# A change to a kernel

A Trainium2 kernel in raw Bass. Each change is traced through the code before it is run; then its result is given, and at the end why.

## The inputs

From the reference program:

~~~python
kernel_name = 'mk_adaln_attn_ffn_d1_seqx_r8_4a5e8a'
~~~

The reference program's inputs, by name, type and shape:

~~~text
x: float32 [32, 32, 256]
cond_2048: float32 [32, 256]
L0_cond_W_ih: float32 [256, 768]
L0_cond_W_hh: float32 [256, 768]
L0_cond_b_ih: float32 [768]
L0_cond_b_hh: float32 [768]
L0_attn_W_delta: float32 [256, 128]
L0_attn_W_dt: float32 [128, 256]
L0_attn_b_dt: float32 [256]
L0_attn_W_B: float32 [256, 16]
L0_attn_W_C: float32 [256, 16]
L0_attn_A_log: float32 [256, 16]
L0_attn_D: float32 [256]
L0_cond2_W_emb: float32 [256, 512]
L0_cond2_b_emb: float32 [512]
L0_cond2_g_norm: float32 [256]
L0_cond2_W_qkv: float32 [256, 768]
L0_cond2_g_q: float32 [16]
L0_cond2_g_k: float32 [16]
L0_cond2_W_out: float32 [256, 256]
L0_ffn_w1: float32 [1024, 256]
L0_ffn_b1: float32 [1024]
L0_ffn_ln_g: float32 [1024]
L0_ffn_ln_b: float32 [1024]
L0_ffn_w2: float32 [256, 1024]
L0_ffn_b2: float32 [256]
~~~

## The kernel

This version passes the check below. Parts that the changes do not touch are left out, as marked.

~~~python
from contextlib import ExitStack
import concourse.bass as bass
from concourse import mybir
F32 = mybir.dt.float32
BF16 = mybir.dt.bfloat16
ALU = mybir.AluOpType
ACT = mybir.ActivationFunctionType
AX = mybir.AxisListType
P = 128
B = 32
T = 32
D = 256
Q = D // P
N = 16
R = 128
TC = 4
NBLK = T // TC
STEP = Q * B
BLK = TC * STEP
W = STEP * N
PAD = TC
HEADS = 16
DH = D // HEADS
F = 1024
FK = F // P
TILES = B * T // P
MAGIC = 1.5 * 2.0 ** 23
EPS_Q, EPS_F = 1e-6, 1e-5
LEAST = 1e-5
def count(i, per, more):
    return i * per + more
def build(nc, t_in, out):
    with ExitStack() as ctx:
        def sb(name, shape, dt=F32):
            return ctx.enter_context(nc.sbuf_tensor(name, shape, dt))
        def pb(name, shape, dt=F32):
            return ctx.enter_context(nc.psum_tensor(name, shape, dt))
        def sem(name):
            return ctx.enter_context(nc.semaphore(name))
# ... lines 40 to 48 left out
        w_out = sb("w_out", [P, Q, D])
        head_ones = sb("head_ones", [P, P])
        mean_ones = sb("mean_ones", [P, P])
        ident_b = sb("ident_b", [P, P], BF16)
        w1i = sb("w1i", [P, Q, F], BF16)
        w2i = sb("w2i", [P, FK, D], BF16)
        b1_all = sb("b1_all", [P, F])
# ... lines 56 to 62 left out
        w_scale = sb("w_scale", [P, 2])
# ... lines 64 to 91 left out
        decay = sb("decay", [P, 2, Q, N, 32])
# ... lines 93 to 98 left out
        banks = pb("banks", [P, 8, 512])
# ... lines 100 to 106 left out
        r1 = gi[:].rearrange("p t c -> p (t c)")
        sq = r1[:, 0:2048].rearrange("p (q c) -> p q c", q=Q)
        rstd = r1[:, 2048:3072]
        v_tok = r1[:, 3072:5120].rearrange("p (i c) -> p i c", i=TILES)
        oT = r1[:, 5120:5632].rearrange("p (k q c) -> p k q c", k=2, q=Q)
        pT = r1[:, 0:2048].rearrange("p (k c) -> p k c", k=4)
        h_act = r1.rearrange("p (i c) -> p i c", i=TILES)
        r2 = read[:].rearrange("p k t q n c -> p (k t q n c)")
        k_split = r2[:, 0:4096].rearrange("p (q e c) -> p q e c", q=Q, e=2)
        qT = r2[:, 4096:6144].rearrange("p (q c) -> p q c", q=Q)
        xn = r2[:, 6144:8192].rearrange("p (q c) -> p q c", q=Q)
        r3 = fed[:].rearrange("p t q n c -> p (t q n c)")
        rs = r3[:, 0:2048].rearrange("p (q c) -> p q c", q=Q)
        e_all = r3.rearrange("p (i c) -> p i c", i=TILES)
        z_tok = steps[:].rearrange("p k t q c -> p (k t q c)").rearrange("p (i c) -> p i c", i=TILES)
        unused = r2[:, 0:F]
# ... lines 123 to 126 left out
        xiT = w_hh[:].rearrange("p q j c -> p (q j c)")[:, 0:T * B].bitcast(BF16).rearrange("p (q c) -> p q c", q=Q)
        r4 = state[:].rearrange("p k q n c -> p (k q n c)")
        x_rnd = r4.rearrange("p (i c) -> p i c", i=TILES)
        x_int = w_ih[:].rearrange("p q c -> p (q c)")[:, 0:T * B].bitcast(BF16).rearrange("p (i c) -> p i c", i=TILES)
        mx = sb("mx", [P, TILES, HEADS])
        den = sb("den", [P, TILES, HEADS])
        st = sb("st", [P, 8, TILES])
# ... lines 134 to 136 left out
        half_m = sb("half_m", [P, TILES])
# ... lines 138 to 216 left out
        oT_ready = sem("oT_ready")
        z_psum = sem("z_psum")
        zc_ready = sem("zc_ready")
        zsq_ready = sem("zsq_ready")
        zmx_ready = sem("zmx_ready")
        c0 = sem("c0")
        c0p = sem("c0p")
        xr1 = sem("xr1")
        xr2 = sem("xr2")
        xt_psum = sem("xt_psum")
        xt_ready = sem("xt_ready")
        h_psum = sem("h_psum")
        hb_ready = sem("hb_ready")
        silu_ready = sem("silu_ready")
        gelu_ready = sem("gelu_ready")
# ... lines 232 to 256 left out
        LOADS_X = [(w_ih, "w_ih"), (cols, "cols")]
        LOADS = [(h_init, "h_init"), (ident, "ident"), (b_hn, "b_hn"), (w_hh, "w_hh"),
                 (w_delta, "w_delta"), (w_bc, "w_bc"), (w_dt, "w_dt"), (a_log, "a_log"), (eye, "eye")]
        LOADS_B = [(w_emb, "w_emb"), (mean_ones, "mean_ones"), (w_out, "w_out"),
                   (w_qkv, "w_qkv"), (head_ones, "head_ones")]
        PROJ = [(g, c0, cn) for c0, cn in ((0, 2 * TC * B), (256, 384), (640, 384)) for g in range(6)]
        AHEAD = 6
        PROJ_BANKS = ys + spare
        SUM_FROM = (0, 0, 3, 8, N)
        def projections(i, s):
            return range(AHEAD + 2 * s, AHEAD + 2 * s + 2) if i == 0 else range(AHEAD + 8 + s, AHEAD + 9 + s)
        DVE_TILES = ((0, 1), (4, 5))
        POOL_TILES = ((2, 3), (6, 7))
        def wait_normed(engine, i):
            half, n = i // 4, i % 2
            engine.wait_ge(yd_ready if i in DVE_TILES[half] else yp_ready, 2 * half + n + 1)
        @block.sync
        def _(sp):
# ... lines 275 to 289 left out
        B_IH, B_HH, B_DT, D_SKIP, B_EMB, G_NORM, G_Q, G_K, EVEN = 0, 6, 12, 14, 16, 20, 22, 23, 24
        ALL_B = 16 * (len(LOADS_B) + 4)
        @block.tensor
        def _(pe):
            def project(k):
                g, c0, cn = PROJ[k]
                bank = PROJ_BANKS[k % 4]
                if k == AHEAD:
                    pe.wait_ge(loaded_xr, 16)
                if k >= 4:
                    pe.wait_ge(gi_sb, k - 3)
                for q in range(Q):
                    mm = pe.matmul(bank[:, 0:cn], w_ih[:, q, g * P:(g + 1) * P], xT[:, q, c0:c0 + cn],
                                   start=(q == 0), stop=(q == Q - 1))
                mm.then_inc(gi_psum, 1)
# ... lines 305 to 323 left out
            def low_rank(i, par):
                bank = prep[1 - par]
                for q in range(Q):
                    pe.matmul(bank[:, 0:TC * 2 * N], w_bc[:, q, :], hs[:, 1 - par, :, q, :],
                              start=(q == 0), stop=(q == Q - 1))
                for q in range(Q):
                    mm = pe.matmul(bank[:, 384:512], w_delta[:, q, :], hs[:, 1 - par, :, q, :],
                                   start=(q == 0), stop=(q == Q - 1))
                mm.then_inc(low_psum, 1)
            def step_size(i, par):
                bank = prep[1 - par]
                pe.wait_ge(low_ready, count(i, 1, 0))
                pe.wait_ge(bc_ready, count(i, 1, 0))
                for q in range(Q):
                    mm = pe.matmul(bank[:, 128:384].rearrange("p (t q b) -> p t q b", t=TC, q=Q)[:, :, q, :],
                                   w_dt[:, q * P:(q + 1) * P], low[:], start=True, stop=True)
                mm.then_inc(v_psum, 1)
            def sum_states(i, par, s):
                bank = ys[1 - par]
                if s == 1:
                    pe.wait_ge(read_ready, count(i, 1, -1))
                    pe.wait_ge(read_pool, count(i, 3, -3))
                for n in range(SUM_FROM[s], SUM_FROM[s + 1]):
                    mm = pe.matmul(bank[:, 0:BLK], ident[:],
                                   read[:, 1 - par, :, :, n, :].rearrange("p t q c -> p (t q) c"),
                                   start=(n == 0), stop=(n == N - 1))
                if s == TC - 1:
                    mm.then_inc(y_done, 1)
            def decay_rates(i, par, s):
                if s == 0:
                    pe.wait_ge(steps_ready, count(i, 4, -4))
                for q in range(Q):
                    pe.wait_ge(decay_ready, count(i, Q * TC, Q * s + q + 1 - 2 * Q * TC))
                    pe.matmul(spare[q][:], steps[:, par, s, q, :], rates[:, q].rearrange("p n c -> p (n c)"),
                              start=True, stop=True).then_inc(da_ready, 1)
            def modulation():
                pe.wait_ge(loaded_b, ALL_B)
                for c in range(2 * Q):
                    for q in range(Q):
                        pe.matmul(prep[1][:, c * B:(c + 1) * B], w_emb[:, q, c * P:(c + 1) * P], h_init[:, q, :],
                                  start=(q == 0), stop=(q == Q - 1))
                pe.wait_ge(wsum_ready, 4)
                for half in range(2):
                    mm = pe.matmul(prep[1][:, 4 * B:4 * B + 2], mean_ones[:], w_sum[:, half], start=(half == 0),
                                   stop=(half == 1))
                mm.then_inc(emb_psum, 1)
# ... lines 370 to 437 left out
            def logits(i):
                if i == 0:
                    pe.wait_ge(qk_ready, 6)
                elif i == 1:
                    pe.wait_ge(v_ready, TILES)
                else:
                    pe.wait_ge(sub_ready, i - 1)
                for half in range(Q):
                    for g in range(4):
                        for r in range(4):
                            c = i * P + 32 * r
                            mm = pe.matmul(banks[32 * r:32 * r + 32, 4 * (i % 2) + g, 64 * half:64 * half + 64],
                                           qT[32 * g:32 * g + 32, half, c:c + 32],
                                           k_split[32 * g:32 * g + 32, half, :, c:c + 32], start=True, stop=True)
                mm.then_inc(s_psum, 1)
            def values(i):
                if i == 0:
                    pe.wait_ge(sub_ready, TILES)
                if i >= 2:
                    pe.wait_ge(zc_ready, i - 1)
                pe.wait_ge(pT_ready, i + 1)
                p_of = pT[:, i % 4].rearrange("p (g h c) -> p g h c", g=4, h=Q)
                for half in range(Q):
                    for r in range(4):
                        for g in range(4):
                            f = half * P + 32 * g
                            mm = pe.matmul(banks[32 * g:32 * g + 32, 4 * (i % 2) + r, 64 * half:64 * half + 64],
                                           v_tok[32 * r:32 * r + 32, i, f:f + 32],
                                           p_of[32 * r:32 * r + 32, g, half, :], start=True, stop=True)
                mm.then_inc(pv_psum, 1)
            def project_out(i):
                pe.wait_ge(oT_ready, i + 1)
                for q in range(Q):
                    mm = pe.matmul(banks[:, 4 * (i % 2), 256:512], oT[:, i % 2, q, :], w_out[:, q, :],
                                   start=(q == 0), stop=(q == Q - 1))
                mm.then_inc(z_psum, 1)
            for i in range(TILES):
                logits(i)
            for i in range(TILES):
                values(i)
                if i >= 1:
                    project_out(i - 1)
            project_out(TILES - 1)
            def turn_x(i):
                if i % 4 == 0:
                    pe.wait_ge(xr2, i // 4 + 1)
                if i >= 2:
                    pe.wait_ge(xt_ready, i - 1)
                at = banks[:, 2 + i % 2, 0:P].bitcast(BF16)
                for q in range(Q):
                    mm = pe.transpose(at[:, q * P:(q + 1) * P], x_int[:, i, q * P:(q + 1) * P], ident_b[:])
                mm.then_inc(xt_psum, 1)
            turn_x(0)
            for i in range(TILES):
                if i + 1 < TILES:
                    turn_x(i + 1)
                pe.wait_ge(xt_ready, i + 1)
                if i >= 2:
                    pe.wait_ge(hb_ready, i - 1)
                for n in range(2):
                    for q in range(Q):
                        mm = pe.matmul(banks[:, 4 + 2 * (i % 2) + n], xiT[:, q, i * P:(i + 1) * P],
                                       w1i[:, q, n * 512:(n + 1) * 512], start=(q == 0), stop=(q == Q - 1))
                mm.then_inc(h_psum, 1)
            def turn_h(i):
                pe.wait_ge(yq2, i + 1)
                if i >= 2:
                    pe.wait_ge(yt_ready, i - 1)
                at = banks[:, i % 2].bitcast(BF16)
                for j in range(FK):
                    mm = pe.transpose(at[:, j * P:(j + 1) * P], y_int[:, i % 4, j * P:(j + 1) * P], ident_b[:])
                mm.then_inc(yt_psum, 1)
            def second_layer(i):
                pe.wait_ge(yt_ready, i + 1)
                if i >= 2:
                    pe.wait_ge(out_ready, i - 1)
                for j in range(FK):
                    mm = pe.matmul(banks[:, 2 + i % 2, 0:D], yiT[:, i % 4, j, :], w2i[:, j, :],
                                   start=(j == 0), stop=(j == FK - 1))
                mm.then_inc(o_psum, 1)
# ... lines 518 to 523 left out
        def _(act):
            def project(k):
                g, c0, cn = PROJ[k]
                act.wait_ge(gi_psum, k + 1)
                if k >= 4:
                    act.wait_ge(gi_g, k - 3)
                act.activation(giT[:, k % 4, 0:cn], PROJ_BANKS[k % 4][:, 0:cn], ACT.Identity,
                               bias=b_rzn[:, g:g + 1]).then_inc(gi_sb, 1)
# ... lines 532 to 537 left out
            def weight_sum(k):
                w, half = k // 2, k % 2
                if k == 0:
                    act.wait_ge(loaded_w, 16)
                else:
                    act.wait_ge(wsum_ready, k)
                act.activation(unused_abs, w_raw[:, w, half * 1024:(half + 1) * 1024], ACT.Abs,
                               accum_out=w_sum[:, half, w:w + 1]).then_inc(wsum_ready, 1)
            def gru_rz(i, s):
                act.wait_ge(gates_ready, count(i, TC, s + 1))
                act.activation(rz[:], gates[s % 2][:, 0:4 * B], ACT.Tanh, scale=0.5).then_inc(rz_ready, 1)
            def gru_n(i, s):
                act.wait_ge(npre_ready, count(i, TC, s + 1))
                act.activation(n_gate[:], n_pre[:], ACT.Tanh).then_inc(n_ready, 1)
            def exp_decay(i, s):
                for q in range(Q):
                    act.wait_ge(da_ready, count(i, Q * TC, Q * s + q + 1 - 2 * Q * TC))
                    if q == 0:
                        act.wait_ge(kept_ready, count(i, TC, s + 1 - 2 * TC))
                    act.activation(decay[:, s % 2, q].rearrange("p n c -> p (n c)"), spare[q][:], ACT.Exp,
                                   scale=-1.0).then_inc(decay_ready, 1)
            def copy_low(i, par):
                act.wait_ge(low_psum, count(i, 1, 0))
                act.activation(low[:], prep[1 - par][:, 384:512], ACT.Copy).then_inc(low_ready, 1)
                for q in range(Q):
                    to = x2T[:, q, :, bass.ds(i * TC + (PAD - TC), TC)].rearrange("p b t -> p t b")
                    act.activation(to, hs[:, 1 - par, :, q, :], ACT.Copy,
                                   scale=cols[:, D_SKIP + q:D_SKIP + q + 1]).then_inc(dh_ready, 1)
            def soft_exp(i, par):
                act.wait_ge(v_psum, count(i, 1, 0))
                for q in range(Q):
                    act.activation(sp_e[:, :, q, :],
                                   prep[1 - par][:, 128:384].rearrange("p (t q b) -> p t q b", t=TC, q=Q)[:, :, q, :],
                                   ACT.Exp, bias=cols[:, B_DT + q:B_DT + q + 1]).then_inc(spe_ready, 1)
            def soft_log(i, par):
                act.wait_ge(spm_ready, count(i, 1, 0))
                act.activation(sp_l[:], sp_e[:], ACT.Ln, bias=1.0).then_inc(spl_ready, 1)
            def spread_steps(i, par):
                act.wait_ge(delta_ready, count(i, 2, 0))
                if isinstance(i, int) and i == 1:
                    act.wait_ge(zeroed, 2)
                for j in range(4):
                    act.activation(steps[32 * j:32 * j + 32, 1 - par, :, :, 32 * j:32 * j + 32].rearrange("p t q b -> p (t q) b"),
                                   deltaT[32 * j:32 * j + 32].rearrange("p t q b -> p (t q) b"), ACT.Copy).then_inc(steps_ready, 1)
# ... lines 582 to 611 left out
            for q in range(Q):
                act.wait_ge(x2c_ready, q + 1)
                act.activation(sq[:, q], x2[:, q], ACT.Square).then_inc(sq_ready, 1)
            act.wait_ge(ssq_psum, 2)
            act.activation(rstd, banks[:, 0:2].rearrange("p k c -> p (k c)"), ACT.Ln, bias=EPS_Q).then_inc(ln_ready, 1)
            act.wait_ge(ln_ready, 1)
            act.activation(rstd, rstd, ACT.Exp, scale=-0.5).then_inc(rstd_ready, 1)
            for c in range(2):
                for half in range(Q):
                    act.wait_ge(qk_psum, 2 * c + half + 1)
                    act.activation(sq[:, half], banks[:, 2 * half:2 * half + 2].rearrange("p k c -> p (k c)"),
                                   ACT.Square).then_inc(qksq_ready, 1)
                if c == 1:
                    act.wait_ge(qk_ready, 2)
# ... lines 626 to 632 left out
            for i in range(TILES):
                act.wait_ge(v_psum2, i + 1)
                act.activation(v_tok[:, i], banks[:, 4 + i % 2, 0:D], ACT.Copy).then_inc(v_ready, 1)
            for i in range(TILES):
                act.wait_ge(sub_ready, i + 1)
                act.activation(e_all[:, i], e_all[:, i], ACT.Exp).then_inc(exp_ready, 1)
            def even_heads(i):
                act.wait_ge(pv_psum, i + 1)
                o_of = banks[:, 4 * (i % 2):4 * (i % 2) + 4, 0:128].rearrange("p r (h e c) -> p h e r c", h=Q, e=2)
                if i >= 2:
                    act.wait_ge(z_psum, i - 1)
                for half in range(Q):
                    act.activation(oT[:, i % 2, half].rearrange("p (r c) -> p r c", r=4), o_of[:, half, 0], ACT.Copy,
                                   scale=cols[:, EVEN:EVEN + 1]).then_inc(oe_ready, 1)
            def take_z(i):
                act.wait_ge(z_psum, i + 1)
                act.activation(z_tok[:, i], banks[:, 4 * (i % 2), 256:512], ACT.Copy).then_inc(zc_ready, 1)
                act.wait_ge(zc_ready, i + 1)
                if i >= 1:
                    act.wait_ge(zsq_ready, i)
                act.activation(x_rnd[:, 0], z_tok[:, i], ACT.Square, accum_out=st[:, 0, i:i + 1]).then_inc(zsq_ready, 1)
            for i in range(TILES):
                even_heads(i)
                if i >= 1:
                    take_z(i - 1)
            take_z(TILES - 1)
            for i in range(TILES):
                act.wait_ge(xt_psum, i + 1)
                act.activation(xiT[:, :, i * P:(i + 1) * P], banks[:, 2 + i % 2, 0:P].bitcast(BF16).rearrange("p (q c) -> p q c", q=Q),
                               ACT.Copy).then_inc(xt_ready, 1)
            HALF = TILES // 2
            for tiles in (range(HALF), range(HALF, TILES)):
                for i in tiles:
                    act.wait_ge(hb_ready, i + 1)
                    act.activation(h_act[:, i], h_act[:, i], ACT.Silu).then_inc(silu_ready, 1)
                for i in tiles:
                    act.wait_ge(silu_ready, i + 1)
                    act.activation(h_act[:, i], h_act[:, i], ACT.Gelu).then_inc(gelu_ready, 1)
            def square(pair):
                for i in (2 * pair, 2 * pair + 1):
                    wait_normed(act, i)
                    if i >= 1:
                        act.wait_ge(ysq_ready, i)
                    act.activation(unused, h_act[:, i], ACT.Square, accum_out=st2[:, 3, i:i + 1]).then_inc(ysq_ready, 1)
            def scale_round(pair):
                act.wait_ge(ysc_ready, pair + 1)
                act.wait_ge(ymx_ready, 2 * pair + 2)
                for i in (2 * pair, 2 * pair + 1):
                    act.activation(h_act[:, i], h_act[:, i], ACT.Identity, scale=st2[:, 7, i:i + 1],
                                   bias=MAGIC).then_inc(yr_ready, 1)
            def copy_turned(pair):
                for i in (2 * pair, 2 * pair + 1):
                    act.wait_ge(yt_psum, i + 1)
                    act.activation(yiT[:, i % 4].rearrange("p j c -> p (j c)"), banks[:, i % 2].bitcast(BF16), ACT.Copy).then_inc(yt_ready, 1)
            for step, pair in ((square, 0), (square, 1), (scale_round, 0), (square, 2), (scale_round, 1), (copy_turned, 0),
                               (copy_turned, 1), (scale_round, 2), (square, 3), (copy_turned, 2), (scale_round, 3),
# ... lines 689 to 691 left out
        def _(dve):
            dve.wait_ge(loaded_x, 48)
            dve.tensor_tensor(b_rzn[:, 0:4], cols[:, B_IH:B_IH + 4], cols[:, B_HH:B_HH + 4], ALU.add).then_inc(bias_ready, 1)
            dve.tensor_copy(b_rzn[:, 4:6], cols[:, B_IH + 4:B_IH + 6]).then_inc(bias_ready, 1)
            def project(k):
                g, c0, cn = PROJ[k]
                dve.wait_ge(gi_sb, k + 1)
                at = (g if g < 4 else g + 2) * B
                dve.transpose(gi[:, c0 // B:(c0 + cn) // B, at:at + B],
                              giT[:, k % 4, 0:cn].rearrange("p (t b) -> p t b", b=B)).then_inc(gi_g, 1)
# ... lines 702 to 732 left out
            def over_n(tile, s):
                return tile[:, s, :].rearrange("p (q c) -> p q c", q=Q).unsqueeze(2).broadcast_to([P, Q, N, 32])
            def states_of(par, s, which):
                at = 2 * N * s + N * which
                return bc[:, par, at:at + N].unsqueeze(1).broadcast_to([P, Q, N]).unsqueeze(3).broadcast_to([P, Q, N, 32])
            def feed(i, par, s):
                if s == 0:
                    dve.wait_ge(ug_ready, count(i, 1, -1))
                    dve.wait_ge(bc_ready, count(i, 1, -1))
                dve.wait_ge(state_ready, count(i, TC, s + 1 - 2 * TC))
                dve.tensor_tensor(fed[:, s], over_n(u_g[:, par], s), states_of(par, s, 0), ALU.mult).then_inc(fed_ready, 1)
            def keep(i, par, s):
                dve.wait_ge(decay_ready, count(i, Q * TC, Q * s + 2 * Q - 2 * Q * TC))
                dve.wait_ge(state_ready, count(i, TC, s - TC))
                dve.tensor_tensor(kept[:], decay[:, s % 2], state[:, (s + 1) % 2], ALU.mult).then_inc(kept_ready, 1)
            def read_out(i, par, s):
                dve.wait_ge(state_ready, count(i, TC, s + 1 - TC))
                dve.tensor_tensor(read[:, par, s], state[:, s % 2], states_of(par, s, 1), ALU.mult).then_inc(read_ready, 1)
            def turn_y(i, par):
                dve.wait_ge(y_done, count(i, 1, -1))
                dve.wait_ge(x2_ready, count(i, 1, -1))
                dve.transpose(yT[:].rearrange("p t q b -> p (t q b)"), ys[1 - par][:, 0:BLK]).then_inc(yT_ready, 1)
                dve.wait_ge(yT_ready, count(i, 1, -1))
                dve.wait_ge(dh_ready, count(i, 2, -4))
                to = x2T[:, :, :, bass.ds(i * TC + (PAD - 3 * TC), TC)].rearrange("p q b t -> p (q b) t")
                dve.tensor_tensor(to, yT[:].rearrange("p t q b -> p (q b) t"), to, ALU.add).then_inc(x2_ready, 1)
            def make_rates():
                dve.wait_ge(a_ready_s, 1)
                for q in range(Q):
                    dve.tensor_tensor(rates[:, q], a_pos[:, q].unsqueeze(2).broadcast_to([P, N, 32]),
                                      eye[:].unsqueeze(1).broadcast_to([P, N, 32]), ALU.mult).then_inc(rates_ready, 1)
# ... lines 764 to 877 left out
            def less_max(i):
                s_of = banks[:, 4 * (i % 2):4 * (i % 2) + 4, 0:128].rearrange("p g (h c) -> p g h c", c=32)
                dve.wait_ge(s_psum, i + 1)
                dve.tensor_reduce(mx[:, i].rearrange("p (g h) -> p g h", g=4), s_of, AX.X, ALU.max).then_inc(mx_ready, 1)
                dve.wait_ge(mx_ready, i + 1)
                dve.tensor_tensor(e_all[:, i].rearrange("p (g h c) -> p g h c", g=4, c=32), s_of,
                                  mx[:, i].rearrange("p (g h) -> p g h", g=4).unsqueeze(3).broadcast_to([P, 4, 4, 32]),
                                  ALU.subtract).then_inc(sub_ready, 1)
            def invert_sums(i):
                dve.wait_ge(exp_ready, i + 1)
                dve.tensor_reduce(den[:, i], e_all[:, i].rearrange("p (h c) -> p h c", c=32), AX.X, ALU.add).then_inc(den_ready, 1)
                dve.wait_ge(den_ready, i + 1)
                dve.reciprocal(den[:, i], den[:, i]).then_inc(inv_ready, 1)
            def turn_probs(i):
                dve.wait_ge(p_ready, i + 1)
                if i >= 4:
                    dve.wait_ge(pv_psum, i - 3)
                dve.transpose(pT[:, i % 4], e_all[:, i]).then_inc(pT_ready, 1)
            def odd_heads(i):
                dve.wait_ge(oe_ready, 2 * i + 2)
                o_of = banks[:, 4 * (i % 2):4 * (i % 2) + 4, 0:128].rearrange("p r (h e c) -> p h e r c", h=Q, e=2)
                for half in range(Q):
                    to = oT[:, i % 2, half].rearrange("p (r c) -> p r c", r=4)
                    last = dve.scalar_tensor_tensor(to, o_of[:, half, 1], cols[:, EVEN + 1:EVEN + 2], to, ALU.mult, ALU.add)
                last.then_inc(oT_ready, 1)
            def largest_z(i):
                dve.wait_ge(zc_ready, i + 1)
                dve.tensor_reduce(st[:, 1, i:i + 1], z_tok[:, i], AX.X, ALU.max, apply_absolute_value=True).then_inc(zmx_ready, 1)
            AFTER = 2
            for i in range(TILES):
# ... lines 908 to 911 left out
                    turn_probs(i - 2 * AFTER)
            for i in range(TILES - AFTER, TILES):
                invert_sums(i)
            for i in range(TILES):
                if i + TILES - 2 * AFTER < TILES:
                    turn_probs(i + TILES - 2 * AFTER)
                odd_heads(i)
                if i >= 1:
                    largest_z(i - 1)
            largest_z(TILES - 1)
            dve.wait_ge(zsq_ready, TILES)
            dve.wait_ge(zmx_ready, TILES)
            dve.tensor_scalar(st[:, 2], st[:, 0], 1.0 / D, EPS_F, ALU.mult, ALU.add).then_inc(c0, 1)
            dve.wait_ge(c0p, 1)
            dve.tensor_tensor(st[:, 4], st[:, 1], st[:, 3], ALU.mult).then_inc(c0, 1)
            dve.wait_ge(c0, 2)
            dve.tensor_scalar(st[:, 4], st[:, 4], LEAST, None, ALU.max).then_inc(c0, 1)
            dve.wait_ge(c0, 3)
            dve.reciprocal(st[:, 5], st[:, 4]).then_inc(c0, 1)
            dve.tensor_scalar(st[:, 6], st[:, 4], 1.0 / 127.0, w_scale[:, 0:1], ALU.mult, ALU.mult).then_inc(c0, 1)
            dve.wait_ge(c0, 5)
            dve.scalar_tensor_tensor(st[:, 7], st[:, 5], 127.0, st[:, 3], ALU.mult, ALU.mult).then_inc(c0, 1)
            dve.wait_ge(c0, 6)
            for i in range(TILES):
                dve.tensor_scalar(x_rnd[:, i], z_tok[:, i], st[:, 7, i:i + 1], MAGIC, ALU.mult, ALU.add).then_inc(xr1, 1)
                if i % 4 == 3:
                    dve.wait_ge(xr1, i + 1)
                    dve.tensor_scalar(x_int[:, i - 3:i + 1], x_rnd[:, i - 3:i + 1], -MAGIC, None, ALU.add).then_inc(xr2, 1)
            for i in range(TILES):
                dve.wait_ge(h_psum, i + 1)
                k = 4 + 2 * (i % 2)
                dve.scalar_tensor_tensor(h_act[:, i], banks[:, k:k + 2].rearrange("p k c -> p (k c)"), st[:, 6, i:i + 1],
                                         b1_all[:], ALU.mult, ALU.add).then_inc(hb_ready, 1)
            def two(k, pair):
                return st2[:, k, 2 * pair:2 * pair + 2]
            def moments(half):
                tiles = range(half * TILES // 2, (half + 1) * TILES // 2)
                for i in tiles:
                    dve.wait_ge(gelu_ready, i + 1)
                    for n in range(2):
                        dve.bn_stats(bn[:, i, n], h_act[:, i, n * 512:(n + 1) * 512]).then_inc(bn_ready, 1)
                for i in tiles:
                    dve.wait_ge(bn_ready, 2 * i + 2)
                    dve.bn_aggr(mv[:, i], bn[:, i].rearrange("p n c -> p (n c)")).then_inc(mv_ready, 1)
                dve.wait_ge(mv_ready, tiles[-1] + 1)
                dve.tensor_scalar(st2[:, 0, tiles[0]:tiles[-1] + 1], mv[:, tiles[0]:tiles[-1] + 1, 1], EPS_F, None,
                                  ALU.add).then_inc(var_ready, 1)
            def normalise_for_pool(half):
                dve.wait_ge(rv_ready, half + 1)
                for i in POOL_TILES[half]:
                    dve.tensor_scalar(h_act[:, i], h_act[:, i], mv[:, i, 0:1], st2[:, 1, i:i + 1], ALU.subtract,
                                      ALU.mult).then_inc(xh_ready, 1)
            def normalise(half):
                for k, i in enumerate(DVE_TILES[half]):
                    dve.scalar_tensor_tensor(h_act[:, i], h_act[:, i], mv[:, i, 0:1], ln_g_all[:], ALU.subtract,
                                             ALU.mult).then_inc(yg_ready, 1)
                for k, i in enumerate(DVE_TILES[half]):
                    dve.wait_ge(yg_ready, 2 * half + k + 1)
                    dve.scalar_tensor_tensor(h_act[:, i], h_act[:, i], st2[:, 1, i:i + 1], ln_b_all[:], ALU.mult,
                                             ALU.add).then_inc(yd_ready, 1)
            def largest(pair):
                for i in (2 * pair, 2 * pair + 1):
                    wait_normed(dve, i)
                    dve.tensor_reduce(st2[:, 4, i:i + 1], h_act[:, i], AX.X, ALU.max, apply_absolute_value=True).then_inc(ymx_ready, 1)
            def mean_square(pair):
                dve.wait_ge(ysq_ready, 2 * pair + 2)
                dve.tensor_scalar(two(3, pair), two(3, pair), 1.0 / F, EPS_F, ALU.mult, ALU.add).then_inc(ms_ready, 1)
            def token_scales(pair):
                dve.wait_ge(rm_ready, pair + 1)
                dve.wait_ge(ymx_ready, 2 * pair + 2)
                dve.tensor_tensor(two(4, pair), two(4, pair), two(5, pair), ALU.mult).then_inc(yq1, 1)
                dve.wait_ge(yq1, 4 * pair + 1)
                dve.tensor_scalar(two(4, pair), two(4, pair), LEAST, None, ALU.max).then_inc(yq1, 1)
                dve.wait_ge(yq1, 4 * pair + 2)
                dve.reciprocal(two(7, pair), two(4, pair)).then_inc(yq1, 1)
                dve.tensor_scalar(two(6, pair), two(4, pair), 1.0 / 127.0, w_scale[:, 1:2], ALU.mult, ALU.mult).then_inc(yq1, 1)
                dve.wait_ge(yq1, 4 * pair + 4)
                dve.scalar_tensor_tensor(two(7, pair), two(7, pair), 127.0, two(5, pair), ALU.mult, ALU.mult).then_inc(ysc_ready, 1)
            def to_integers(pair):
                for i in (2 * pair, 2 * pair + 1):
                    dve.wait_ge(yr_ready, i + 1)
                    if i >= 4:
                        dve.wait_ge(yt_psum, i - 3)
                    dve.tensor_scalar(y_int[:, i % 4], h_act[:, i], -MAGIC, None, ALU.add).then_inc(yq2, 1)
            def finish(pair):
                for i in (2 * pair, 2 * pair + 1):
                    dve.wait_ge(o_psum, i + 1)
                    dve.scalar_tensor_tensor(outs[:, i], banks[:, 2 + i % 2, 0:D], st2[:, 6, i:i + 1], res[:, i], ALU.mult,
                                             ALU.add).then_inc(out_ready, 1)
            for step, which in ((moments, 0), (normalise_for_pool, 0), (normalise, 0), (largest, 0),
                                (moments, 1), (mean_square, 0), (normalise_for_pool, 1), (largest, 1), (token_scales, 0),
                                (mean_square, 1), (normalise, 1), (token_scales, 1), (to_integers, 0), (largest, 2),
                                (mean_square, 2), (to_integers, 1), (finish, 0), (token_scales, 2), (largest, 3),
                                (finish, 1), (mean_square, 3), (to_integers, 2), (token_scales, 3), (finish, 2),
# ... lines 1006 to 1008 left out
        def _(pool):
            for q in range(Q):
                pool.memset(decay[:, 1, q, 0:1], 0.0).then_inc(decay_ready, 1)
            for h in range(2):
                pool.memset(state[:, 0, h, 0:1], 0.0).then_inc(kept_ready, 1)
# ... lines 1014 to 1018 left out
            for s in range(1, TC):
                pool.memset(read[:, 1, s], 0.0).then_inc(read_pool, 1)
            pool.memset(half_m[:], -0.5).then_inc(pad_ready, 1)
            pool.memset(x2T[:, :, :, 0:PAD], 0.0).then_inc(pad_ready, 1)
            pool.memset(yT[:], 0.0).then_inc(x2_ready, 1)
            pool.wait_ge(pad_ready, 2)
            def add_fed(i, par, s):
                pool.wait_ge(kept_ready, count(i, TC, s + 3 - 2 * TC))
                pool.wait_ge(fed_ready, count(i, TC, s + 1 - 2 * TC))
                if s == 2:
                    pool.wait_ge(read_ready, count(i, 1, 0))
                pool.tensor_tensor(state[:, s % 2], kept[:], fed[:, s], ALU.add).then_inc(state_ready, 1)
            def read_out(i, par, s):
                if s == 1:
                    pool.wait_ge(bc_ready, count(i, 1, -1))
                pool.wait_ge(state_ready, count(i, TC, s + 1 - TC))
                c = bc[:, par, 2 * N * s + N:2 * N * s + 2 * N].unsqueeze(1).broadcast_to([P, Q, N])
                pool.tensor_tensor(read[:, par, s], state[:, s % 2], c.unsqueeze(3).broadcast_to([P, Q, N, 32]),
                                   ALU.mult).then_inc(read_pool, 1)
            def body(i, par):
                add_fed(i, par, 0)
                add_fed(i, par, 1)
                read_out(i, par, 1)
                add_fed(i, par, 2)
                read_out(i, par, 2)
                add_fed(i, par, 3)
                read_out(i, par, 3)
# ... lines 1046 to 1055 left out
                pool.wait_ge(inv_ready, i + 1)
                e_of = e_all[:, i].rearrange("p (h c) -> p h c", c=32)
                pool.tensor_tensor(e_of, e_of, den[:, i].unsqueeze(2).broadcast_to([P, HEADS, 32]), ALU.mult).then_inc(p_ready, 1)
            pool.wait_ge(c0, 1)
            pool.tensor_tensor(st[:, 3], st[:, 2], half_m[:], ALU.pow).then_inc(c0p, 1)
            def inverse_roots(done, n, ready, from_row, to_row, at):
                pool.wait_ge(done, n)
                pool.tensor_tensor(st2[:, to_row, at], st2[:, from_row, at], half_m[:, at], ALU.pow).then_inc(ready, 1)
            def of_variances(half):
                inverse_roots(var_ready, half + 1, rv_ready, 0, 1, slice(half * TILES // 2, (half + 1) * TILES // 2))
            def of_squares(pair):
                inverse_roots(ms_ready, pair + 1, rm_ready, 3, 5, slice(2 * pair, 2 * pair + 2))
            def gain_and_bias(n):
                i = (POOL_TILES[0] + POOL_TILES[1])[n]
                pool.wait_ge(xh_ready, n + 1)
                pool.tensor_tensor(h_act[:, i], h_act[:, i], ln_g_all[:], ALU.mult).then_inc(pg_ready, 1)
                pool.wait_ge(pg_ready, n + 1)
                pool.tensor_tensor(h_act[:, i], h_act[:, i], ln_b_all[:], ALU.add).then_inc(yp_ready, 1)
            for step, which in ((of_variances, 0), (gain_and_bias, 0), (gain_and_bias, 1), (of_variances, 1), (of_squares, 0),
                                (gain_and_bias, 2), (of_squares, 1), (gain_and_bias, 3), (of_squares, 2), (of_squares, 3)):
                step(which)
def lay_out(inputs):
# ... lines 1078 to 1080 left out
    def rows(w):
        return w.reshape(-1, P, w.shape[1]).transpose(1, 0, 2)
    def columns(v):
        return v.reshape(-1, P).T
    return {
# ... lines 1086 to 1091 left out
        "cols": np.concatenate([columns(g[k]) for k in ("L0_cond_b_ih", "L0_cond_b_hh", "L0_attn_b_dt", "L0_attn_D", "L0_cond2_b_emb",
                                                          "L0_cond2_g_norm")]
                               + [np.tile(g["L0_cond2_g_q"], P // DH)[:, None], np.tile(g["L0_cond2_g_k"], P // DH)[:, None],
# ... lines 1095 to 1103 left out
        "eye": np.tile(np.eye(32, dtype=np.float32), (4, 1)),
    }
def kernel(**inputs):
    import numpy as np
    import concourse.bacc as bacc
    from concourse.bass_utils import run_bass_kernel_spmd
    nc = bacc.Bacc("TRN2", target_bir_lowering=False, num_devices=1)
    arrays = {f"in_{k}": np.ascontiguousarray(v) for k, v in lay_out(inputs).items()}
    t_in = {k[3:]: nc.dram_tensor(k, a.shape, mybir.dt.from_np(a.dtype), kind="ExternalInput").ap()
            for k, a in arrays.items()}
    out = nc.dram_tensor("out_0", (B * T, D), F32, kind="ExternalOutput").ap()
    build(nc, t_in, out)
    r = run_bass_kernel_spmd(nc, [arrays], core_ids=[0])
    return r.results[0]["out_0"].reshape(B, T, D)
~~~

## The check

Each version is built for the chip and then run in the instruction-level simulator with its race detector on. The run must end, and the outputs must be finite and agree with the reference within bounds. A version can fail by a data race, a semaphore race, a deadlock, NaN or inf, wrong values, a read of memory that it has not written, or a refusal by the build. The simulator fills memory that was never written with NaN and refuses most reads of bytes that still belong to an earlier tile.

## Change 1, to the kernel above

~~~diff
--- before.py
+++ after.py
@@ -107,14 +107,14 @@
         r1 = gi[:].rearrange("p t c -> p (t c)")
         sq = r1[:, 0:2048].rearrange("p (q c) -> p q c", q=Q)
         rstd = r1[:, 2048:3072]
-        v_tok = r1[:, 3072:5120].rearrange("p (i c) -> p i c", i=TILES)
-        oT = r1[:, 5120:5632].rearrange("p (k q c) -> p k q c", k=2, q=Q)
-        pT = r1[:, 0:2048].rearrange("p (k c) -> p k c", k=4)
+        v_tok = decay[:].rearrange("p k q n c -> p (k q n c)").rearrange("p (i c) -> p i c", i=TILES)
         h_act = r1.rearrange("p (i c) -> p i c", i=TILES)
         r2 = read[:].rearrange("p k t q n c -> p (k t q n c)")
         k_split = r2[:, 0:4096].rearrange("p (q e c) -> p q e c", q=Q, e=2)
         qT = r2[:, 4096:6144].rearrange("p (q c) -> p q c", q=Q)
         xn = r2[:, 6144:8192].rearrange("p (q c) -> p q c", q=Q)
+        oT = r2[:, 1024:1536].rearrange("p (k q c) -> p k q c", k=2, q=Q)
+        pT = r2[:, 6144:8192].rearrange("p (k c) -> p k c", k=4)
         r3 = fed[:].rearrange("p t q n c -> p (t q n c)")
         rs = r3[:, 0:2048].rearrange("p (q c) -> p q c", q=Q)
         e_all = r3.rearrange("p (i c) -> p i c", i=TILES)
@@ -219,8 +219,9 @@
         zc_ready = sem("zc_ready")
         zsq_ready = sem("zsq_ready")
         zmx_ready = sem("zmx_ready")
-        c0 = sem("c0")
-        c0p = sem("c0p")
+        zms_ready = sem("zms_ready")
+        rz_root_ready = sem("rz_root_ready")
+        xs = sem("xs")
         xr1 = sem("xr1")
         xr2 = sem("xr2")
         xt_psum = sem("xt_psum")
@@ -267,6 +268,11 @@
             return range(AHEAD + 2 * s, AHEAD + 2 * s + 2) if i == 0 else range(AHEAD + 8 + s, AHEAD + 9 + s)
         DVE_TILES = ((0, 1), (4, 5))
         POOL_TILES = ((2, 3), (6, 7))
+        HALF = TILES // 2
+        def values_bank(i):
+            return 4 * (i % 2) if i < HALF else 0
+        def z_bank(i):
+            return 4 * (i % 2) if i < HALF else 4
         def wait_normed(engine, i):
             half, n = i // 4, i % 2
             engine.wait_ge(yd_ready if i in DVE_TILES[half] else yp_ready, 2 * half + n + 1)
@@ -453,52 +459,61 @@
             def values(i):
                 if i == 0:
                     pe.wait_ge(sub_ready, TILES)
-                if i >= 2:
+                if 2 <= i <= HALF:
                     pe.wait_ge(zc_ready, i - 1)
+                if i == HALF:
+                    pe.wait_ge(oT_ready, HALF)
+                if i > HALF:
+                    pe.wait_ge(oT_ready, i)
                 pe.wait_ge(pT_ready, i + 1)
                 p_of = pT[:, i % 4].rearrange("p (g h c) -> p g h c", g=4, h=Q)
                 for half in range(Q):
                     for r in range(4):
                         for g in range(4):
                             f = half * P + 32 * g
-                            mm = pe.matmul(banks[32 * g:32 * g + 32, 4 * (i % 2) + r, 64 * half:64 * half + 64],
+                            mm = pe.matmul(banks[32 * g:32 * g + 32, values_bank(i) + r, 64 * half:64 * half + 64],
                                            v_tok[32 * r:32 * r + 32, i, f:f + 32],
                                            p_of[32 * r:32 * r + 32, g, half, :], start=True, stop=True)
                 mm.then_inc(pv_psum, 1)
             def project_out(i):
                 pe.wait_ge(oT_ready, i + 1)
                 for q in range(Q):
-                    mm = pe.matmul(banks[:, 4 * (i % 2), 256:512], oT[:, i % 2, q, :], w_out[:, q, :],
+                    mm = pe.matmul(banks[:, z_bank(i), 256:512], oT[:, i % 2, q, :], w_out[:, q, :],
                                    start=(q == 0), stop=(q == Q - 1))
                 mm.then_inc(z_psum, 1)
+            def turn_x(i):
+                if i % HALF == 0:
+                    pe.wait_ge(xr2, i // HALF + 1)
+                if i >= 1:
+                    pe.wait_ge(xt_ready, i)
+                if i == 0:
+                    pe.wait_ge(oT_ready, HALF)
+                at = banks[:, 5, 0:P].bitcast(BF16)
+                for q in range(Q):
+                    mm = pe.transpose(at[:, q * P:(q + 1) * P], x_int[:, i, q * P:(q + 1) * P], ident_b[:])
+                mm.then_inc(xt_psum, 1)
+            def first_layer(i):
+                pe.wait_ge(xt_ready, i + 1)
+                if i >= 1:
+                    pe.wait_ge(hb_ready, i)
+                for n in range(2):
+                    for q in range(Q):
+                        mm = pe.matmul(banks[:, 6 + n], xiT[:, q, i * P:(i + 1) * P],
+                                       w1i[:, q, n * 512:(n + 1) * 512], start=(q == 0), stop=(q == Q - 1))
+                mm.then_inc(h_psum, 1)
             for i in range(TILES):
                 logits(i)
             for i in range(TILES):
                 values(i)
                 if i >= 1:
                     project_out(i - 1)
+                if i >= HALF:
+                    turn_x(i - HALF)
+                    first_layer(i - HALF)
             project_out(TILES - 1)
-            def turn_x(i):
-                if i % 4 == 0:
-                    pe.wait_ge(xr2, i // 4 + 1)
-                if i >= 2:
-                    pe.wait_ge(xt_ready, i - 1)
-                at = banks[:, 2 + i % 2, 0:P].bitcast(BF16)
-                for q in range(Q):
-                    mm = pe.transpose(at[:, q * P:(q + 1) * P], x_int[:, i, q * P:(q + 1) * P], ident_b[:])
-                mm.then_inc(xt_psum, 1)
-            turn_x(0)
-            for i in range(TILES):
-                if i + 1 < TILES:
-                    turn_x(i + 1)
-                pe.wait_ge(xt_ready, i + 1)
-                if i >= 2:
-                    pe.wait_ge(hb_ready, i - 1)
-                for n in range(2):
-                    for q in range(Q):
-                        mm = pe.matmul(banks[:, 4 + 2 * (i % 2) + n], xiT[:, q, i * P:(i + 1) * P],
-                                       w1i[:, q, n * 512:(n + 1) * 512], start=(q == 0), stop=(q == Q - 1))
-                mm.then_inc(h_psum, 1)
+            for i in range(HALF, TILES):
+                turn_x(i)
+                first_layer(i)
             def turn_h(i):
                 pe.wait_ge(yq2, i + 1)
                 if i >= 2:
@@ -638,7 +653,7 @@
                 act.activation(e_all[:, i], e_all[:, i], ACT.Exp).then_inc(exp_ready, 1)
             def even_heads(i):
                 act.wait_ge(pv_psum, i + 1)
-                o_of = banks[:, 4 * (i % 2):4 * (i % 2) + 4, 0:128].rearrange("p r (h e c) -> p h e r c", h=Q, e=2)
+                o_of = banks[:, values_bank(i):values_bank(i) + 4, 0:128].rearrange("p r (h e c) -> p h e r c", h=Q, e=2)
                 if i >= 2:
                     act.wait_ge(z_psum, i - 1)
                 for half in range(Q):
@@ -646,28 +661,38 @@
                                    scale=cols[:, EVEN:EVEN + 1]).then_inc(oe_ready, 1)
             def take_z(i):
                 act.wait_ge(z_psum, i + 1)
-                act.activation(z_tok[:, i], banks[:, 4 * (i % 2), 256:512], ACT.Copy).then_inc(zc_ready, 1)
+                act.activation(z_tok[:, i], banks[:, z_bank(i), 256:512], ACT.Copy).then_inc(zc_ready, 1)
                 act.wait_ge(zc_ready, i + 1)
                 if i >= 1:
                     act.wait_ge(zsq_ready, i)
-                act.activation(x_rnd[:, 0], z_tok[:, i], ACT.Square, accum_out=st[:, 0, i:i + 1]).then_inc(zsq_ready, 1)
+                act.activation(unused[:, 0:D], z_tok[:, i], ACT.Square, accum_out=st[:, 0, i:i + 1]).then_inc(zsq_ready, 1)
+            def copy_x(i):
+                act.wait_ge(xt_psum, i + 1)
+                act.activation(xiT[:, :, i * P:(i + 1) * P], banks[:, 5, 0:P].bitcast(BF16).rearrange("p (q c) -> p q c", q=Q),
+                               ACT.Copy).then_inc(xt_ready, 1)
+            def silu(i):
+                act.wait_ge(hb_ready, i + 1)
+                act.activation(h_act[:, i], h_act[:, i], ACT.Silu).then_inc(silu_ready, 1)
+            def gelu(i):
+                act.wait_ge(silu_ready, i + 1)
+                act.activation(h_act[:, i], h_act[:, i], ACT.Gelu).then_inc(gelu_ready, 1)
             for i in range(TILES):
                 even_heads(i)
                 if i >= 1:
                     take_z(i - 1)
+                if i >= HALF:
+                    copy_x(i - HALF)
+                    if i > HALF:
+                        silu(i - HALF - 1)
             take_z(TILES - 1)
-            for i in range(TILES):
-                act.wait_ge(xt_psum, i + 1)
-                act.activation(xiT[:, :, i * P:(i + 1) * P], banks[:, 2 + i % 2, 0:P].bitcast(BF16).rearrange("p (q c) -> p q c", q=Q),
-                               ACT.Copy).then_inc(xt_ready, 1)
-            HALF = TILES // 2
-            for tiles in (range(HALF), range(HALF, TILES)):
-                for i in tiles:
-                    act.wait_ge(hb_ready, i + 1)
-                    act.activation(h_act[:, i], h_act[:, i], ACT.Silu).then_inc(silu_ready, 1)
-                for i in tiles:
-                    act.wait_ge(silu_ready, i + 1)
-                    act.activation(h_act[:, i], h_act[:, i], ACT.Gelu).then_inc(gelu_ready, 1)
+            silu(HALF - 1)
+            for i in range(HALF):
+                gelu(i)
+                copy_x(HALF + i)
+            for i in range(HALF, TILES):
+                silu(i)
+            for i in range(HALF, TILES):
+                gelu(i)
             def square(pair):
                 for i in (2 * pair, 2 * pair + 1):
                     wait_normed(act, i)
@@ -895,7 +920,7 @@
                 dve.transpose(pT[:, i % 4], e_all[:, i]).then_inc(pT_ready, 1)
             def odd_heads(i):
                 dve.wait_ge(oe_ready, 2 * i + 2)
-                o_of = banks[:, 4 * (i % 2):4 * (i % 2) + 4, 0:128].rearrange("p r (h e c) -> p h e r c", h=Q, e=2)
+                o_of = banks[:, values_bank(i):values_bank(i) + 4, 0:128].rearrange("p r (h e c) -> p h e r c", h=Q, e=2)
                 for half in range(Q):
                     to = oT[:, i % 2, half].rearrange("p (r c) -> p r c", r=4)
                     last = dve.scalar_tensor_tensor(to, o_of[:, half, 1], cols[:, EVEN + 1:EVEN + 2], to, ALU.mult, ALU.add)
@@ -912,36 +937,47 @@
                     turn_probs(i - 2 * AFTER)
             for i in range(TILES - AFTER, TILES):
                 invert_sums(i)
+            def x_scales(half):
+                at = slice(half * HALF, (half + 1) * HALF)
+                dve.wait_ge(zsq_ready, (half + 1) * HALF)
+                dve.wait_ge(zmx_ready, (half + 1) * HALF)
+                dve.tensor_scalar(st[:, 2, at], st[:, 0, at], 1.0 / D, EPS_F, ALU.mult, ALU.add).then_inc(zms_ready, 1)
+                dve.wait_ge(rz_root_ready, half + 1)
+                dve.tensor_tensor(st[:, 4, at], st[:, 1, at], st[:, 3, at], ALU.mult).then_inc(xs, 1)
+                dve.wait_ge(xs, 5 * half + 1)
+                dve.tensor_scalar(st[:, 4, at], st[:, 4, at], LEAST, None, ALU.max).then_inc(xs, 1)
+                dve.wait_ge(xs, 5 * half + 2)
+                dve.reciprocal(st[:, 5, at], st[:, 4, at]).then_inc(xs, 1)
+                dve.tensor_scalar(st[:, 6, at], st[:, 4, at], 1.0 / 127.0, w_scale[:, 0:1], ALU.mult, ALU.mult).then_inc(xs, 1)
+                dve.wait_ge(xs, 5 * half + 4)
+                dve.scalar_tensor_tensor(st[:, 7, at], st[:, 5, at], 127.0, st[:, 3, at], ALU.mult, ALU.mult).then_inc(xs, 1)
+            def quantise_x(half):
+                dve.wait_ge(xs, 5 * half + 5)
+                tiles = range(half * HALF, (half + 1) * HALF)
+                for i in tiles:
+                    dve.tensor_scalar(x_rnd[:, i], z_tok[:, i], st[:, 7, i:i + 1], MAGIC, ALU.mult, ALU.add).then_inc(xr1, 1)
+                dve.wait_ge(xr1, tiles[-1] + 1)
+                dve.tensor_scalar(x_int[:, tiles[0]:tiles[-1] + 1], x_rnd[:, tiles[0]:tiles[-1] + 1], -MAGIC, None,
+                                  ALU.add).then_inc(xr2, 1)
+            def scale_back(i):
+                dve.wait_ge(h_psum, i + 1)
+                dve.scalar_tensor_tensor(h_act[:, i], banks[:, 6:8].rearrange("p k c -> p (k c)"), st[:, 6, i:i + 1],
+                                         b1_all[:], ALU.mult, ALU.add).then_inc(hb_ready, 1)
             for i in range(TILES):
                 if i + TILES - 2 * AFTER < TILES:
                     turn_probs(i + TILES - 2 * AFTER)
                 odd_heads(i)
                 if i >= 1:
                     largest_z(i - 1)
+                if i == HALF:
+                    x_scales(0)
+                    quantise_x(0)
+                if i > HALF:
+                    scale_back(i - HALF - 1)
             largest_z(TILES - 1)
-            dve.wait_ge(zsq_ready, TILES)
-            dve.wait_ge(zmx_ready, TILES)
-            dve.tensor_scalar(st[:, 2], st[:, 0], 1.0 / D, EPS_F, ALU.mult, ALU.add).then_inc(c0, 1)
-            dve.wait_ge(c0p, 1)
-            dve.tensor_tensor(st[:, 4], st[:, 1], st[:, 3], ALU.mult).then_inc(c0, 1)
-            dve.wait_ge(c0, 2)
-            dve.tensor_scalar(st[:, 4], st[:, 4], LEAST, None, ALU.max).then_inc(c0, 1)
-            dve.wait_ge(c0, 3)
-            dve.reciprocal(st[:, 5], st[:, 4]).then_inc(c0, 1)
-            dve.tensor_scalar(st[:, 6], st[:, 4], 1.0 / 127.0, w_scale[:, 0:1], ALU.mult, ALU.mult).then_inc(c0, 1)
-            dve.wait_ge(c0, 5)
-            dve.scalar_tensor_tensor(st[:, 7], st[:, 5], 127.0, st[:, 3], ALU.mult, ALU.mult).then_inc(c0, 1)
-            dve.wait_ge(c0, 6)
-            for i in range(TILES):
-                dve.tensor_scalar(x_rnd[:, i], z_tok[:, i], st[:, 7, i:i + 1], MAGIC, ALU.mult, ALU.add).then_inc(xr1, 1)
-                if i % 4 == 3:
-                    dve.wait_ge(xr1, i + 1)
-                    dve.tensor_scalar(x_int[:, i - 3:i + 1], x_rnd[:, i - 3:i + 1], -MAGIC, None, ALU.add).then_inc(xr2, 1)
-            for i in range(TILES):
-                dve.wait_ge(h_psum, i + 1)
-                k = 4 + 2 * (i % 2)
-                dve.scalar_tensor_tensor(h_act[:, i], banks[:, k:k + 2].rearrange("p k c -> p (k c)"), st[:, 6, i:i + 1],
-                                         b1_all[:], ALU.mult, ALU.add).then_inc(hb_ready, 1)
+            scale_back(HALF - 1)
+            x_scales(1)
+            quantise_x(1)
             def two(k, pair):
                 return st2[:, k, 2 * pair:2 * pair + 2]
             def moments(half):
@@ -998,8 +1034,10 @@
                     dve.wait_ge(o_psum, i + 1)
                     dve.scalar_tensor_tensor(outs[:, i], banks[:, 2 + i % 2, 0:D], st2[:, 6, i:i + 1], res[:, i], ALU.mult,
                                              ALU.add).then_inc(out_ready, 1)
-            for step, which in ((moments, 0), (normalise_for_pool, 0), (normalise, 0), (largest, 0),
-                                (moments, 1), (mean_square, 0), (normalise_for_pool, 1), (largest, 1), (token_scales, 0),
+            moments(0)
+            for i in range(HALF, TILES):
+                scale_back(i)
+            for step, which in ((normalise_for_pool, 0), (normalise, 0), (largest, 0), (moments, 1), (mean_square, 0), (normalise_for_pool, 1), (largest, 1), (token_scales, 0),
                                 (mean_square, 1), (normalise, 1), (token_scales, 1), (to_integers, 0), (largest, 2),
                                 (mean_square, 2), (to_integers, 1), (finish, 0), (token_scales, 2), (largest, 3),
                                 (finish, 1), (mean_square, 3), (to_integers, 2), (token_scales, 3), (finish, 2),
@@ -1056,8 +1094,10 @@
                 pool.wait_ge(inv_ready, i + 1)
                 e_of = e_all[:, i].rearrange("p (h c) -> p h c", c=32)
                 pool.tensor_tensor(e_of, e_of, den[:, i].unsqueeze(2).broadcast_to([P, HEADS, 32]), ALU.mult).then_inc(p_ready, 1)
-            pool.wait_ge(c0, 1)
-            pool.tensor_tensor(st[:, 3], st[:, 2], half_m[:], ALU.pow).then_inc(c0p, 1)
+            for half in range(2):
+                at = slice(half * HALF, (half + 1) * HALF)
+                pool.wait_ge(zms_ready, half + 1)
+                pool.tensor_tensor(st[:, 3, at], st[:, 2, at], half_m[:, at], ALU.pow).then_inc(rz_root_ready, 1)
             def inverse_roots(done, n, ready, from_row, to_row, at):
                 pool.wait_ge(done, n)
                 pool.tensor_tensor(st2[:, to_row, at], st2[:, from_row, at], half_m[:, at], ALU.pow).then_inc(ready, 1)
~~~

### Trace

1. Hunks in order.
- Views: `v_tok` moves to `decay`, `oT` to `r2[:, 1024:1536]`, `pT` to `r2[:, 6144:8192]`.
- Semaphores: `c0`, `c0p` go; `zms_ready`, `rz_root_ready`, `xs` arrive.
- `HALF` = 4, `values_bank`, `z_bank`: values in banks 0-3 and z in bank 4 from tile 4 on.
- PE: `values` waits change; `turn_x` uses bank 5, `first_layer` banks 6-7; tiles 0-3 run inside the values loop, 4-7 after it.
- ACT: banks follow; Square scratch becomes `unused[:, 0:D]`; `copy_x`, `silu`, `gelu` are interleaved.
- DVE: `x_scales`, `quantise_x`, `scale_back` per half; `moments(0)` now precedes `scale_back(4..7)`.
- Pool: the pow is split in two halves.

2. Views. `decay` holds 2*2*16*32 = 2048 fp32, and `v_tok` needs 8*256 = 2048. Its previous use by name in the printed lines is the recurrence; the code between is partly left out. `h_act` covers all 8192 columns of `r1`; tiles 0-3 take 0:4096. The old `v_tok` (3072:5120) would have been hit by the early `scale_back(3)`, and the old `pT` by `scale_back(0)`; both have moved. The old `oT` at 5120 has moved too.

3. Does the new `oT` hit a live `k_split`? `k_split` is read by `logits`. The first `oT` write waits `pv_psum` 1, and `values(0)` follows every `logits` on PE. The Trainium skill's TensorE page says MATMULs start and complete in program order. That closes it. `unused[:, 0:256]` is disjoint from `oT` at 1024. `square` reuses `unused` only after `yd_ready`, behind DVE's wait on `zsq_ready` 8.

4. Does the new `pT` hit a live `xn`? `pT[:, 0]` waits `p_ready` 1, which needs `exp_ready` 1. ACT issues the exps after waiting `v_psum2` for all eight tiles, so the V products are done. Any other reader of `xn` is in left-out lines. `qT` ends at 6144, clear of it.

5. Scratch and scale rows. `x_rnd` is no longer the Square's target, so `quantise_x(0)` cannot meet a later Square there. `xs` rises 5 per half: waits 1, 2, 4, 5, then 6, 7, 9, 10, all matching. The half-0 wait for 5 also covers `st[:, 6]` for `scale_back`. Pool waits `zms_ready` 1 and 2 and writes only its half of `st[:, 3]`; DVE waits `rz_root_ready` accordingly. Operands are SBUF, legal on Pool.

6. PSUM around the seam. `values(4)` writes banks 0-3 after `zc_ready` 3 and `oT_ready` 4, so z(2) and heads(2) have been read. `project_out(3)` uses bank 4 after `oT_ready` 4. `turn_x(0)` on bank 5 and `first_layer(0)` on 6-7 follow the same wait, which ends the reads of heads(3). `values(5)` waits `oT_ready` 5, covering heads(4).

7. Bank 4 is written by `project_out(4)`, (5), (6), (7) with no printed `zc_ready` wait beyond `values(4)`. Is z(3) read before z(4) lands? `turn_x(0)` waited `xr2` 1, which needs `zsq_ready` 4, and ACT waited `zc_ready` 4 before that Square. For z(4) against `project_out(5)`: `first_layer(1)` waited `xt_ready` 2, and `copy_x(1)` follows `take_z(4)`, which itself waits `zc_ready` 5. `first_layer(2)` and `first_layer(3)` carry `xt_ready` 3 and 4 likewise, giving 6 and 7. No collision.

8. Does the values loop stall at its first trip with the MLP, i = 4? PE: `values(4)`, `project_out(3)` (z_psum 4), then waits `xr2` 1. ACT: `even_heads(4)`, `take_z(3)`, giving zsq 4. DVE: `odd_heads(4)`, `largest_z(3)`, `x_scales(0)`; Pool is free because `invert_sums` finished for all 8. `xr2` reaches 1, `turn_x(0)`, `copy_x(0)`, `first_layer(0)` go. At i = 5, `first_layer(1)` needs `hb_ready` 1: DVE's `odd_heads(5)`, `largest_z(4)`, `scale_back(0)` have their inputs, since `project_out(4)` came before `turn_x(1)`. ACT's `silu(0)` then follows. i = 6 and 7 repeat with hb 2 and 3. It advances.

9. Seam after the loop. PE: `project_out(7)`. ACT: `take_z(7)`, then `silu(3)`. DVE: `largest_z(7)`, `scale_back(3)` (hb_ready 4), `x_scales(1)`, `quantise_x(1)` (xr2 2). All of these proceed.

10. Second half, each queue in its printed order.
- ACT: `gelu(0)`, `copy_x(4)`, `gelu(1)`, `copy_x(5)`, `gelu(2)`, `copy_x(6)`, `gelu(3)`, `copy_x(7)`.
- PE: `turn_x(4)`, `first_layer(4)`, `turn_x(5)`, `first_layer(5)`, `turn_x(6)`, and so on.
- DVE: `moments(0)`, then `scale_back(4)`.

PE `first_layer(4)` waits `xt_ready` 5 and `hb_ready` 4: both met. `turn_x(5)` waits `xt_ready` 5: met, so xt_psum is 6. ACT does `gelu(1)`, `copy_x(5)`, `gelu(2)`; `gelu_ready` is 3. ACT then enters `copy_x(6)`: `act.wait_ge(xt_psum, i + 1)`, value 7.

11. Who brings `xt_psum` to 7? `turn_x(6)`, behind `first_layer(5)` on PE. That has `pe.wait_ge(hb_ready, i)` = 5. `hb_ready` stands at 4; its fifth increment is `scale_back(4)`.

12. Can DVE reach `scale_back(4)`? It is behind `moments(0)`, whose loop over tiles 0-3 executes `dve.wait_ge(gelu_ready, i + 1)`, up to 4. The fourth `gelu_ready` increment is `gelu(3)`, behind `copy_x(6)` on ACT. So ACT waits for PE (xt_psum 7), PE waits for DVE (hb_ready 5), and DVE waits for ACT (gelu_ready 4). Does anything else raise these counts? Each has one printed producer, `turn_x`, `scale_back` and `gelu`, and none has spare increments. The removed code had DVE finish all eight h tiles before `moments`, so this circle did not exist.

13. Weighing. The buffer moves and PSUM handovers close, apart from readers in left-out lines. The three-engine cycle depends on counts alone, so it holds on every schedule and no output is finished. The forecast is a deadlock in the second half of the first MLP layer, with `xt_psum` at 6, `hb_ready` at 4 and `gelu_ready` at 3.

Verdict before the run: it deadlocks (chance of passing: 2 in 100).

### Result

The version deadlocked.

~~~text
DeadlockException: Deadlock detected!
simulate(): machine quiescent with 53 timeline(s) still parked — deadlock:
  core 0 I-1332: parked on SemWait { wait: SyncWait { sync_type: semaphore, id: 192, ant_name: Some("hb_ready"), wait_mode: sem_ge_imm, wait_value: Some(5), wait_reg: None }, receive_overhead_ns: 29 }
  core 0 I-2043: parked on SemWait { wait: SyncWait { sync_type: semaphore, id: 189, ant_name: Some("xt_psum"), wait_mode: sem_ge_imm, wait_value: Some(7), wait_reg: None }, receive_overhead_ns: 8 }
[cut]
~~~

## Trying a fix

Steps 10 to 12 found it: `hb_ready` 5 is `first_layer(5)`'s wait, `xt_psum` 7 is `copy_x(6)`'s. A repair must free `scale_back(4)` from `gelu(3)`; putting `moments(0)` after the second-half `scale_back` calls does so and keeps ACT's interleaving of `gelu` and `copy_x`.

~~~diff
--- before.py
+++ after.py
@@ -1035,7 +1035,7 @@
                     dve.scalar_tensor_tensor(outs[:, i], banks[:, 2 + i % 2, 0:D], st2[:, 6, i:i + 1], res[:, i], ALU.mult,
                                              ALU.add).then_inc(out_ready, 1)
-            moments(0)
             for i in range(HALF, TILES):
                 scale_back(i)
+            moments(0)
             for step, which in ((normalise_for_pool, 0), (normalise, 0), (largest, 0), (moments, 1), (mean_square, 0), (normalise_for_pool, 1), (largest, 1), (token_scales, 0),
                                 (mean_square, 1), (normalise, 1), (token_scales, 1), (to_integers, 0), (largest, 2),
~~~

`scale_back(4)` now needs only `h_psum` 5, from `first_layer(4)`, whose `xt_ready` 5 and `hb_ready` 4 are met. Tiles 5 to 7 follow in turn, so `copy_x(6)` and `gelu(3)` run and `moments(0)` gets `gelu_ready` 4. No count or buffer changes. The remaining risk is a race that the deadlock hid; the printed handovers look closed. Chance of passing: 86 in 100.

The patched version passed the check.

The run confirms that the new order on DVE ends the circle (the patched version was not run on a chip). It cures the fault and gives up the change's placing of `moments(0)` before `scale_back(4)`. "A repair must free `scale_back(4)` from `gelu(3)`" is too strong: by the code, ACT could instead issue `gelu(0)` to `gelu(3)` before `copy_x(4)`, with DVE's order left alone.

## Why change 1 failed

The rule comes from the code: a wait at the head of an in-order queue blocks every later increment on that queue. Before the change, no engine's wait in this layer depended on an increment queued behind a wait that depended on it in turn. A chip would hang too (not run); the Trainium skill's page Debugging Trainium Hangs names unsatisfiable semaphore waits as a usual cause.

The trace in hindsight. The forecast was right, by the real cause. Steps 10 to 12 decided it, and their stalled counts recount correctly. Step 2 overstates two hits on the old views: `scale_back(3)` waits for `h_psum` 4, which PE raises after `values(7)`, so `v_tok` is read by then, and `scale_back(0)` comes after `odd_heads(5)`, so the `pT` slots of tiles 4 and 5 are read; the live loss would have been the slot of tile 7, under `scale_back(1)`.

Step 2 left the earlier readers of `decay` to omitted lines, and step 4 did the same for other readers of `xn`. The patched version keeps both moved views and passes, so the simulator finds no race in them; that settles nothing about the chip. The same pass supports steps 5 to 8 on the split scales, the bank handovers and the first-half interleave. No second fault showed.

To carry over. When a change interleaves work across several in-order queues, run each queue's printed order to the first wait it cannot pass, and follow the missing increment back through the waits ahead of it in its own queue: a chain that returns to the wait where it began, or that ends at a count nothing raises, is a deadlock; here the circle closed only at the third second-half tile, after two had been turned.
